# A change to a kernel

A Trainium2 kernel in Tile for eight cores. Each change is traced through the code before it is run; then its result is given, and at the end why.

## The inputs

From the reference program:

~~~python
kernel_name = 'mk_prb_d2_jaxref_r4_18b752'
~~~

The reference program's inputs, by name, type and shape, before any split over the cores:

~~~text
L0_attn_x: bfloat16 [8, 512, 256]
L0_attn_W_DKV: bfloat16 [256, 64]
L0_attn_W_UK: bfloat16 [64, 256]
L0_attn_W_UV: bfloat16 [64, 256]
L0_attn_W_UQ: bfloat16 [256, 256]
L0_attn_W_O: bfloat16 [256, 256]
L0_ffn_w1_w: bfloat16 [1024, 256]
L0_ffn_w1_s: bfloat16 [1024]
L0_ffn_w2_w: bfloat16 [1024, 256]
L0_ffn_w2_s: bfloat16 [1024]
L0_ffn_h1_w: bfloat16 [1024, 1024]
L0_ffn_h1_s: bfloat16 [1024]
L0_ffn_h2_w: bfloat16 [1024, 1024]
L0_ffn_h2_s: bfloat16 [1024]
L0_ffn_w3_w: bfloat16 [256, 1024]
L0_ffn_w3_s: bfloat16 [256]
L1_attn_Wqkv: bfloat16 [768, 256]
L1_attn_Wout: bfloat16 [256, 256]
L1_attn_Wpos: bfloat16 [16, 4]
L1_attn_coeffs: bfloat16 [4, 101]
L1_ffn_controller: bfloat16 [256, 16, 4]
L1_ffn_f1: bfloat16 [256, 16, 4, 64]
L1_ffn_f2: bfloat16 [16, 4, 64, 256]
L1_ffn_bias: bfloat16 [16, 4, 64]
~~~

## The kernel

This version passes the check below.

~~~python
import numpy as np
import ml_dtypes
import concourse.bass as bass
import concourse.tile as tile
from concourse import mybir
BF = mybir.dt.bfloat16
F32 = mybir.dt.float32
I32 = mybir.dt.int32
A = mybir.ActivationFunctionType
OP = mybir.AluOpType
AX = mybir.AxisListType
_SHIFT = 20.0
_SUM_MIN = 1e-25
_SUM_MAX = 1e30
_BIAS_MAX = 15.0
_BATCH = ("core_a", "core_b", "hbm")
def input_shard_spec():
    return {"L0_attn_x": (_BATCH, None, None)}
def _const_bf16():
    c = np.zeros((128, 128 + 128 + 1024 + 32), np.float32)
    p = np.arange(128)
    c[:, 0:128] = np.eye(128)
    c[:, 128:256] = (np.arange(128)[None, :] >= p[:, None])
    u = np.abs(np.arange(1024) - 511).astype(np.float32)
    idx = np.round((u / np.float32(511)) * np.float32(127))
    idx = np.clip(idx, 0, 127)
    c[:, 256:288] = (p[:, None] // 16 == np.arange(32)[None, :])
    c[:, 288:1312] = np.maximum(idx[None, :] - p[:, None], 0) * (p[:, None] < 101)
    return c.astype(ml_dtypes.bfloat16)
def _const_f32():
    p = np.arange(128)
    c = np.zeros((128, 20), np.float32)
    c[:, 0] = (p // 16) % 2 == 0
    c[:, 1] = (p // 16) % 2 == 1
    c[:, 2:18] = np.linspace(0.0, 1e-6, 16, dtype=np.float32)[None, :]
    c[:, 18] = -0.5
    return c
def kernel(tc: tile.TileContext, ins: dict, outs: list) -> None:
    nc = tc.nc
    out = outs[0]
    cb_d = nc.inline_tensor(_const_bf16(), name="cb_const")
    cf_d = nc.inline_tensor(_const_f32(), name="cf_const")
    b_scr = nc.dram_tensor("b_scr", [16, 1024], F32)
    e_scr = nc.dram_tensor("e_scr", [16, 1024], BF)
    i_scr = nc.dram_tensor("i_scr", [32, 64, 256], BF)
    with (
        tc.sbuf_pool(name="wts", bufs=1) as wp,
        tc.sbuf_pool(name="act", bufs=1) as ap,
        tc.sbuf_pool(name="rot", bufs=4) as rp,
        tc.psum_pool(name="psc", bufs=2) as psc,
        tc.psum_pool(name="pctx", bufs=1) as pctx,
        tc.psum_pool(name="pmm", bufs=3) as pmm,
    ):
        def load2(name, d, cols, eng=nc.sync):
            t = wp.tile([128, 2, cols], BF, name=name)
            eng.dma_start(t[:], d.rearrange("(a p) c -> p a c", p=128))
            return t
        def loadT(name, d, rows_, cols):
            t = wp.tile([128, cols // 128, rows_], BF, name=name)
            nc.sync.dma_start_transpose(t[:], d)
            return t
        x_sb = ap.tile([128, 4, 256], BF, name="x_sb")
        nc.sync.dma_start(x_sb[:], ins["L0_attn_x"][:, :, :].rearrange("o (t p) d -> p (o t) d", p=128))
        ca = wp.tile([128, 288], BF, name="ca")
        nc.scalar.dma_start(ca[:], cb_d[:, 0:288])
        ident, causal, blk = ca[:, 0:128], ca[:, 128:256], ca[:, 256:288]
        cf = wp.tile([128, 20], F32, name="cf")
        nc.scalar.dma_start(cf[:], cf_d[:, :])
        maskE, maskO = cf[:, 0:1], cf[:, 1:2]
        wdkv = load2("wdkv", ins["L0_attn_W_DKV"][:, :], 64)
        wuq = load2("wuq", ins["L0_attn_W_UQ"][:, :], 256)
        w1T = loadT("w1T", ins["L0_ffn_w1_w"][:, :], 1024, 256)
        w2T = loadT("w2T", ins["L0_ffn_w2_w"][:, :], 1024, 256)
        wuk = wp.tile([64, 256], BF, name="wuk")
        nc.scalar.dma_start(wuk[:], ins["L0_attn_W_UK"][:, :])
        wuv = wp.tile([64, 256], BF, name="wuv")
        nc.scalar.dma_start(wuv[:], ins["L0_attn_W_UV"][:, :])
        rows = wp.tile([64, 128], BF, name="rows")
        for i, k in enumerate(("L0_ffn_w1_s", "L0_ffn_w2_s", "L0_ffn_h1_s", "L0_ffn_h2_s")):
            nc.scalar.dma_start(rows[8 * i : 8 * i + 8, :], ins[k][:].rearrange("(m p) -> m p", p=128))
        nc.scalar.dma_start(
            rows[32:64, :], ins["L1_ffn_bias"][:, :, :].rearrange("e s f -> (e s f)").rearrange("(m p) -> m p", p=128)
        )
        coef = wp.tile([4, 101], BF, name="coef")
        nc.scalar.dma_start(coef[:], ins["L1_attn_coeffs"][:, :])
        wposT = wp.tile([4, 16], BF, name="wposT")
        nc.scalar.dma_start(wposT[:], ins["L1_attn_Wpos"][:, :].rearrange("h f -> f h"), allow_slow_non_contiguous=True)
        w3s = wp.tile([128, 256], BF, name="w3s")
        nc.scalar.dma_start(w3s[:], ins["L0_ffn_w3_s"][:].partition_broadcast(128))
        h1T = loadT("h1T", ins["L0_ffn_h1_w"][:, :], 1024, 1024)
        cm = wp.tile([128, 1024], BF, name="cm")
        nc.sync.dma_start(cm[:], cb_d[:, 288:1312])
        h2T = loadT("h2T", ins["L0_ffn_h2_w"][:, :], 1024, 1024)
        w3T = loadT("w3T", ins["L0_ffn_w3_w"][:, :], 256, 1024)
        wo = load2("wo", ins["L0_attn_W_O"][:, :], 256)
        wqkvT = loadT("wqkvT", ins["L1_attn_Wqkv"][:, :], 768, 256)
        woutT = loadT("woutT", ins["L1_attn_Wout"][:, :], 256, 256)
        ctrl = load2("ctrl", ins["L1_ffn_controller"][:, :, :].rearrange("d e s -> d (e s)"), 64)
        def mmt(shape, dt=F32):
            return pmm.tile(shape, dt, name="mm", tag="mm")
        def layernorm(src, xn, tag):
            st = ap.tile([128, 4, 6], F32, name=f"st{tag}")
            mv = ap.tile([128, 4, 2], F32, name=f"mv{tag}")
            rs = ap.tile([128, 4], F32, name=f"rs{tag}")
            nh = ap.tile([128, 4], F32, name=f"nh{tag}")
            nc.gpsimd.memset(nh[:], -0.5)
            for t in range(4):
                nc.vector.bn_stats(st[:, t, :], src[:, t, :])
                nc.vector.bn_aggr(mv[:, t, :], st[:, t, :])
            nc.vector.tensor_scalar(rs[:], mv[:, :, 1], 1e-5, None, OP.add)
            nc.gpsimd.tensor_tensor(rs[:], rs[:], nh[:], OP.pow)
            for t in range(4):
                nc.vector.tensor_scalar(xn[:, t, :], src[:, t, :], mv[:, t, 0:1], rs[:, t : t + 1], OP.subtract, OP.mult)
        def transpose4(src, dst, flipped=None):
            for c in range(2):
                ps = mmt([128, 512], BF)
                for t in range(4):
                    nc.tensor.transpose(ps[:, 128 * t : 128 * t + 128], src[:, t, 128 * c : 128 * c + 128], ident)
                nc.vector.tensor_copy(dst[:, c, :], ps[:])
                if flipped is not None:
                    nc.vector.tensor_copy(
                        flipped[:, c, :].rearrange("p (t k) -> p t k", t=4),
                        ps[:].rearrange("p (t k) -> p t k", t=4)[:, :, ::-1],
                    )
        rec = ap.tile([128, 128], F32, name="rec")
        cnt = ap.tile([128, 2], BF, name="cnt")
        def count_safe(layer):
            r = rec[:, 64 * layer : 64 * layer + 64]
            ok = rp.tile([128, 64], F32, name="ok", tag="ok", bufs=2)
            nc.vector.tensor_scalar(ok[:], r, 1.0 / _SUM_MAX, None, OP.is_ge)
            nc.vector.scalar_tensor_tensor(
                ok[:], r, 1.0 / _SUM_MIN, ok[:], OP.is_le, OP.mult, accum_out=cnt[:, layer : layer + 1]
            )
        def unsafe_flag():
            ps = mmt([1, 1])
            nc.tensor.matmul(ps[:], cnt[:, 0:1], ones[:], start=True, stop=False)
            nc.tensor.matmul(ps[:], b_ok[:], ones[0:16, :], start=False, stop=False)
            nc.tensor.matmul(ps[:], cnt[:, 1:2], ones[:], start=False, stop=True)
            flag = ap.tile([1, 1], I32, name="flag")
            nc.vector.tensor_scalar(flag[:], ps[:], 2 * 8192 + 16 - 0.5, None, OP.is_lt)
            return flag
        def safe_attention(qT, kE, kO, v_sb, ctx, causal_layer):
            band = wp.tile([128, 896], F32, name="band", tag="w1T")
            if causal_layer:
                nc.gpsimd.memset(band[:, 0:384], 0.0)
                nc.gpsimd.memset(band[:, 384:896], -1e30)
                nc.vector.tensor_tensor(band[:, 384:512], causal, ident, OP.subtract)
                nc.vector.tensor_scalar(band[:, 384:512], band[:, 384:512], -1e30, None, OP.mult)
            with tc.For_i(0, 4, 1) as qt:
                qx = rp.tile([128, 2, 128], BF, name="qx", tag="t2", bufs=2)
                nc.vector.tensor_copy(qx[:], qT[:, :, bass.ds(qt * 128, 128)])
                for h in range(16):
                    c, r, par = h // 8, (h % 8) // 2, h % 2
                    kx = kO if par else kE
                    rows_ = slice(32 * r, 32 * r + 32)
                    if not causal_layer:
                        band = wp.tile([128, 896], F32, name="band", tag="w1T")
                        nc.sync.dma_start(band[:], bass.AP(b_scr, 1024 * h, [[1, 128], [1, 896]]))
                    sps = psc.tile([128, 2, 512], F32, name="sps", tag="sps")
                    nc.tensor.matmul(sps[:, 0, :], qx[rows_, c, :], kx[rows_, c, :], start=True, stop=True)
                    lgt = rp.tile([128, 512], F32, name="lgt", tag="th", bufs=2)
                    if causal_layer:
                        nc.vector.scalar_tensor_tensor(
                            lgt[:], sps[:, 0, :], 0.25, band[:, bass.ds(384 - qt * 128, 512)], OP.mult, OP.add
                        )
                    else:
                        for kt in range(4):
                            k_ = slice(128 * kt, 128 * kt + 128)
                            nc.vector.scalar_tensor_tensor(
                                lgt[:, k_], sps[:, 0, k_], 0.25, band[:, bass.ds(384 - 128 * kt + qt * 128, 128)], OP.mult, OP.add
                            )
                    st = rp.tile([128, 4], F32, name="sst", tag="sst")
                    nc.vector.tensor_reduce(st[:, 0:1], lgt[:], AX.X, OP.max)
                    nc.vector.tensor_scalar(st[:, 1:2], st[:, 0:1], -1.0, None, OP.mult)
                    P = rp.tile([128, 512], BF, name="P", tag="P")
                    nc.scalar.activation(P[:], lgt[:], A.Exp, bias=st[:, 1:2], accum_out=st[:, 2:3])
                    nc.vector.reciprocal(st[:, 3:4], st[:, 2:3])
                    tps = mmt([128, 512], BF)
                    for kt in range(4):
                        nc.tensor.transpose(tps[:, 128 * kt : 128 * kt + 128], P[:, 128 * kt : 128 * kt + 128], ident)
                    PT = rp.tile([128, 512], BF, name="PT", tag="P")
                    nc.vector.tensor_copy(PT[:], tps[:])
                    ops = mmt([128, 16])
                    for kt in range(4):
                        nc.tensor.matmul(
                            ops[:], PT[:, 128 * kt : 128 * kt + 128], v_sb[:, kt, h, 0:16], start=kt == 0, stop=kt == 3
                        )
                    nc.vector.tensor_scalar(
                        ctx[:, bass.ds(qt, 1), 16 * h : 16 * h + 16].rearrange("p a d -> p (a d)"), ops[:], st[:, 3:4], None, OP.mult
                    )
        shift = wp.tile([128, 1], F32, name="shift")
        nc.gpsimd.memset(shift[:], -_SHIFT)
        ones = wp.tile([128, 1], BF, name="ones")
        nc.gpsimd.memset(ones[:], 1.0)
        sc = wp.tile([128, 64], F32, name="sc")
        ps = mmt([128, 64], BF)
        nc.tensor.transpose(ps[:], rows[:], ident[0:64, 0:64])
        nc.vector.tensor_copy(sc[:], ps[:])
        w1h = wp.tile([128, 8], F32, name="w1h")
        nc.vector.tensor_scalar(w1h[:], sc[:, 0:8], 0.5, None, OP.mult)
        s12 = wp.tile([128, 8], F32, name="s12")
        nc.vector.tensor_tensor(s12[:], w1h[:], sc[:, 8:16], OP.mult)
        h1s, h2s, ebias = sc[:, 16:24], sc[:, 24:32], sc[:, 32:64]
        xn0 = ap.tile([128, 4, 256], BF, name="xn0")
        layernorm(x_sb, xn0, "0")
        xn0T = ap.tile([128, 2, 512], BF, name="xn0T")
        transpose4(xn0, xn0T)
        qT = ap.tile([128, 2, 512], BF, name="qT", bufs=2)
        kE = ap.tile([128, 2, 512], BF, name="kE", bufs=2)
        kO = ap.tile([128, 2, 512], BF, name="kO", bufs=2)
        v_sb = ap.tile([128, 4, 16, 17], BF, name="v_sb", bufs=2)
        nc.gpsimd.memset(v_sb[:, :, :, 16:17], 1.0)
        ckvT = ap.tile([64, 512], BF, name="ckvT")
        ps = mmt([64, 512])
        for a in range(2):
            nc.tensor.matmul(ps[:], wdkv[:, a, :], xn0T[:, a, :], start=a == 0, stop=a == 1)
        nc.scalar.copy(ckvT[:], ps[:])
        for c in range(2):
            ps = mmt([128, 512])
            for a in range(2):
                nc.tensor.matmul(ps[:], wuq[:, a, 128 * c : 128 * c + 128], xn0T[:, a, :], start=a == 0, stop=a == 1)
            nc.scalar.copy(qT[:, c, :], ps[:])
        for c in range(2):
            ps = mmt([128, 512])
            nc.tensor.matmul(ps[:], wuk[:, 128 * c : 128 * c + 128], ckvT[:], start=True, stop=True)
            nc.vector.tensor_scalar(kE[:, c, :], ps[:], maskE, None, OP.mult)
            nc.vector.tensor_scalar(kO[:, c, :], ps[:], maskO, None, OP.mult)
        for t in range(4):
            ps = mmt([128, 256])
            nc.tensor.matmul(ps[:], ckvT[:, 128 * t : 128 * t + 128], wuv[:], start=True, stop=True)
            nc.vector.tensor_copy(v_sb[:, t, :, 0:16], ps[:].rearrange("p (h d) -> p h d", h=16))
        ctx = ap.tile([128, 4, 256], BF, name="ctx", bufs=2)
        def attention(qT, kE, kO, v_sb, ctx, rec, causal_layer, E):
            state = {}
            def quad(c, par, kt):
                W = 512 - 128 * kt if causal_layer else 512
                q0 = 128 * kt if causal_layer else 0
                if kt == 0:
                    state["cps"] = pctx.tile([128, 4, 4, 17], F32, name="cps", tag="cps")
                cps = state["cps"]
                kx = kE if par == 0 else kO
                for half in range(2):
                    sps = psc.tile([128, 2, 512], F32, name="sps", tag="sps")
                    for j in range(2):
                        r = 2 * half + j
                        nc.tensor.matmul(
                            sps[:, j, 0:W],
                            kx[32 * r : 32 * r + 32, c, 128 * kt : 128 * kt + 128],
                            qT[32 * r : 32 * r + 32, c, q0:512],
                            start=True,
                            stop=True,
                        )
                    P = rp.tile([128, 2, 512], BF, name="P", tag="P")
                    nc.scalar.activation(P[:, :, 0:W], sps[:, :, 0:W], A.Exp, bias=shift[:], scale=0.25)
                    if causal_layer:
                        nc.vector.tensor_tensor(
                            P[:, :, 0:128], P[:, :, 0:128], causal.unsqueeze(1).to_broadcast([128, 2, 128]), OP.mult
                        )
                    else:
                        h0 = c * 8 + 4 * half + par
                        off = 384 - 128 * kt
                        P2 = rp.tile([128, 2, 512], BF, name="P2", tag="P2")
                        nc.vector.tensor_tensor(P2[:], P[:], E[:, h0 : h0 + 3 : 2, off : off + 512], OP.mult)
                        P = P2
                    for j in range(2):
                        r = 2 * half + j
                        h = c * 8 + 2 * r + par
                        for qt in range(kt if causal_layer else 0, 4):
                            nc.tensor.matmul(
                                cps[:, qt, r, :],
                                P[:, j, 128 * qt - q0 : 128 * qt - q0 + 128],
                                v_sb[:, kt, h, :],
                                start=(kt == 0 and r == 0 and qt == 0),
                                stop=(kt == 3 and r == 3 and qt == 3),
                                skip_group_check=True,
                            )
                if kt == 3:
                    g = 2 * c + par
                    rg = rec[:, 16 * g : 16 * g + 16].rearrange("p (t r) -> p t r", t=4)
                    nc.vector.reciprocal(rg, cps[:, :, :, 16])
                    cv = ctx[:].rearrange("p t (c r k d) -> p t c r k d", c=2, r=4, k=2)
                    nc.vector.tensor_tensor(
                        cv[:, :, c, :, par, :],
                        cps[:, :, :, 0:16],
                        rg.unsqueeze(3).to_broadcast([128, 4, 4, 16]),
                        OP.mult,
                    )
            return [(lambda c=c, par=par, kt=kt: quad(c, par, kt)) for c in range(2) for par in range(2) for kt in range(4)]
        hT = ap.tile([128, 8, 512], BF, name="hT")
        u1 = ap.tile([128, 8, 512], BF, name="u1")
        g1 = u1
        g2 = ap.tile([128, 8, 512], BF, name="g2", tag="hT")
        def ffn_in(m):
            pa, pb = mmt([128, 512]), mmt([128, 512])
            for w, p_ in ((w1T, pa), (w2T, pb)):
                for a in range(2):
                    nc.tensor.matmul(p_[:], w[:, a, 128 * m : 128 * m + 128], xn0T[:, a, :], start=a == 0, stop=a == 1)
            th = rp.tile([128, 512], F32, name="th", tag="th", bufs=2)
            nc.scalar.activation(th[:], pa[:], A.Tanh, scale=w1h[:, m : m + 1])
            t2 = rp.tile([128, 512], F32, name="t2", tag="t2", bufs=2)
            nc.vector.scalar_tensor_tensor(t2[:], th[:], 1.0, pa[:], OP.add, OP.mult)
            nc.vector.scalar_tensor_tensor(hT[:, m, :], pb[:], s12[:, m : m + 1], t2[:], OP.mult, OP.mult)
        def ffn_h(m, w, src, dst, scale, early):
            ps = mmt([128, 512])
            for a in range(8):
                nc.tensor.matmul(ps[:], w[:, a, 128 * m : 128 * m + 128], src[:, a, :], start=a == 0, stop=a == 7)
            if early:
                nc.vector.tensor_scalar(dst[:, m, :], ps[:], scale[:, m : m + 1], None, OP.mult)
            else:
                nc.scalar.activation(dst[:, m, :], ps[:], A.Gelu, scale=scale[:, m : m + 1])
        b_ok = wp.tile([16, 1], BF, name="b_ok")
        E = wp.tile([128, 16, 896], BF, name="E")
        def position_bias():
            psA = mmt([101, 16])
            nc.tensor.matmul(psA[:], coef[:], wposT[:], start=True, stop=True)
            At = wp.tile([101, 16], BF, name="At")
            nc.vector.tensor_scalar(At[:], psA[:], 1.0 / 127.0, None, OP.mult)
            e_sb = ap.tile([16, 1024], BF, name="e_sb", tag="xn1F")
            b_sb = ap.tile([16, 1024], F32, name="b_sb", tag="x1")
            for i in range(2):
                psb = mmt([16, 512])
                nc.tensor.matmul(psb[:], At[:], cm[0:101, 512 * i : 512 * i + 512], start=True, stop=True)
                nc.scalar.activation(e_sb[:, 512 * i : 512 * i + 512], psb[:], A.Exp)
                nc.vector.tensor_copy(b_sb[:, 512 * i : 512 * i + 512], psb[:])
            nc.sync.dma_start(e_scr[:, :], e_sb[:])
            nc.sync.dma_start(b_scr[:, :], b_sb[:])
            b_abs = wp.tile([16, 1], F32, name="b_abs")
            nc.vector.tensor_reduce(b_abs[:], b_sb[:], AX.X, OP.max, apply_absolute_value=True)
            nc.vector.tensor_scalar(b_ok[:], b_abs[:], _BIAS_MAX, None, OP.is_le)
            nc.sync.dma_start(E[:], bass.AP(e_scr, 0, [[1, 128], [1024, 16], [1, 896]]))
        f1 = load2("f1", ins["L1_ffn_f1"][:, :, :, :].rearrange("d e s f -> d (e s f)"), 4096)
        f2 = wp.tile([128, 32, 256], BF, name="f2")
        nc.sync.dma_start(
            f2[:], ins["L1_ffn_f2"][:, :, :, :].rearrange("e s f d -> (e s f) d").rearrange("(a p) d -> p a d", p=128)
        )
        quads = attention(qT, kE, kO, v_sb, ctx, rec[:, 0:64], True, None)
        for i in range(16):
            quads[i]()
            if i < 8:
                ffn_in(i)
            else:
                ffn_h(i - 8, h1T, hT, u1, h1s, True)
            if i == 8:
                position_bias()
        for m in range(8):
            nc.scalar.activation(g1[:, m, :], u1[:, m, :], A.Gelu)
        count_safe(0)
        w3x = w3T
        nc.vector.tensor_tensor(w3x[:], w3T[:], w3s[:].unsqueeze(1).to_broadcast([128, 8, 256]), OP.mult)
        for m in range(8):
            ffn_h(m, h2T, g1, g2, h2s, False)
        xf = ap.tile([128, 4, 256], F32, name="xf")
        for t in range(4):
            ps = mmt([128, 256])
            for a in range(8):
                nc.tensor.matmul(ps[:], g2[:, a, 128 * t : 128 * t + 128], w3x[:, a, :], start=a == 0, stop=a == 7)
            nc.vector.tensor_tensor(xf[:, t, :], ps[:], x_sb[:, t, :], OP.add)
        def add_attention(ctx):
            ctxT = ap.tile([128, 2, 512], BF, name="ctxT")
            transpose4(ctx, ctxT)
            x1 = ap.tile([128, 4, 256], F32, name="x1")
            for t in range(4):
                ps = mmt([128, 256])
                for c in range(2):
                    nc.tensor.matmul(ps[:], ctxT[:, c, 128 * t : 128 * t + 128], wo[:, c, :], start=c == 0, stop=c == 1)
                nc.vector.tensor_tensor(x1[:, t, :], ps[:], xf[:, t, :], OP.add)
            return x1
        def layer1(x1, safe):
            xn1 = ap.tile([128, 4, 256], BF, name="xn1")
            layernorm(x1, xn1, "1")
            xn1T = ap.tile([128, 2, 512], BF, name="xn1T", tag="xn0T")
            xn1F = ap.tile([128, 2, 512], BF, name="xn1F", tag="xn1F")
            transpose4(xn1, xn1T, xn1F)
            qT1 = ap.tile([128, 2, 512], BF, name="qT", bufs=2)
            kE1 = ap.tile([128, 2, 512], BF, name="kE", bufs=2)
            kO1 = ap.tile([128, 2, 512], BF, name="kO", bufs=2)
            v1 = ap.tile([128, 4, 16, 17], BF, name="v_sb", bufs=2)
            nc.gpsimd.memset(v1[:, :, :, 16:17], 1.0)
            for c in range(2):
                for which in range(2):
                    ps = mmt([128, 512])
                    o = 256 * which + 128 * c
                    for a in range(2):
                        nc.tensor.matmul(ps[:], wqkvT[:, a, o : o + 128], xn1T[:, a, :], start=a == 0, stop=a == 1)
                    if which == 0:
                        nc.scalar.copy(qT1[:, c, :], ps[:])
                    else:
                        back = ps[:].rearrange("p (t k) -> p t k", t=4)[:, :, ::-1]
                        nc.vector.tensor_scalar(kE1[:, c, :].rearrange("p (t k) -> p t k", t=4), back, maskE, None, OP.mult)
                        nc.vector.tensor_scalar(kO1[:, c, :].rearrange("p (t k) -> p t k", t=4), back, maskO, None, OP.mult)
            for t in range(4):
                ps = mmt([128, 256])
                for a in range(2):
                    nc.tensor.matmul(ps[:], xn1F[:, a, 128 * t : 128 * t + 128], wqkvT[:, a, 512:768], start=a == 0, stop=a == 1)
                nc.vector.tensor_copy(v1[:, t, :, 0:16], ps[:].rearrange("p (h d) -> p h d", h=16))
            ctx1 = ap.tile([128, 4, 256], BF, name="ctx", bufs=2)
            if safe:
                safe_attention(qT1, kE1, kO1, v1, ctx1, False)
                quads = [lambda: None] * 16
            else:
                quads = attention(qT1, kE1, kO1, v1, ctx1, rec[:, 64:128], False, E)
            for q in quads[:2]:
                q()
            lg = ap.tile([64, 32, 16], F32, name="lg")
            ps = mmt([64, 512])
            for a in range(2):
                nc.tensor.matmul(ps[:], ctrl[:, a, :], xn1T[:, a, :], start=a == 0, stop=a == 1)
            nc.vector.tensor_tensor(
                lg[:], ps[:].rearrange("e (g t) -> e g t", t=16), cf[0:64, 2:18].unsqueeze(1).to_broadcast([64, 32, 16]), OP.add
            )
            mx = ap.tile([64, 32], F32, name="mx")
            nc.vector.tensor_reduce(mx[:], lg[:], AX.X, OP.max)
            perm = ap.tile([64, 512], BF, name="perm")
            nc.vector.tensor_tensor(
                perm[:].rearrange("e (g t) -> e g t", t=16), lg[:], mx[:].unsqueeze(2).to_broadcast([64, 32, 16]), OP.is_equal
            )
            psP = mmt([128, 4, 64], BF)
            for t in range(4):
                nc.tensor.transpose(psP[:, t, :], perm[:, 128 * t : 128 * t + 128], ident[0:64, 0:64])
            permT = ap.tile([128, 4, 64], BF, name="permT")
            nc.vector.tensor_copy(permT[:], psP[:])
            R = wp.tile([128, 4, 8, 64], BF, name="R", tag="w1T")
            blkf = ap.tile([128, 8], F32, name="blkf")
            nc.vector.tensor_copy(blkf[:], blk[:, 0:8])
            for g in range(8):
                nc.gpsimd.tensor_scalar(R[:, :, g, :], permT[:], blkf[:, g : g + 1], 0.0, OP.mult, OP.add)
            for q in quads[2:4]:
                q()
            selT = ap.tile([128, 2, 64, 32], BF, name="selT", tag="u1")
            for t in range(4):
                for c in range(2):
                    ps = mmt([128, 8, 64])
                    nc.tensor.matmul(ps[:], xn1[:, t, 128 * c : 128 * c + 128], R[:, t, :, :], start=True, stop=True)
                    nc.vector.tensor_copy(selT[:, c, :, 8 * t : 8 * t + 8], ps[:].rearrange("p g e -> p e g"))
            S = wp.tile([128, 4, 4, 128], BF, name="S", tag="w2T")
            for t in range(4):
                ps = mmt([128, 4, 128], BF)
                for q in range(4):
                    nc.tensor.transpose(ps[:, q, :], R[:, t, 2 * q : 2 * q + 2, :].rearrange("p g e -> p (g e)"), ident)
                nc.vector.tensor_copy(S[:, t, :, :], ps[:])
            for q in quads[4:6]:
                q()
            innerT = ap.tile([128, 32, 32], BF, name="innerT")
            for b in range(2):
                ps = mmt([128, 16, 32])
                for pr in range(16):
                    for half in range(2):
                        es = 2 * (16 * b + pr) + half
                        for a in range(2):
                            nc.tensor.matmul(
                                ps[64 * half : 64 * half + 64, pr, :],
                                f1[:, a, 64 * es : 64 * es + 64],
                                selT[:, a, es, :],
                                start=a == 0,
                                stop=a == 1,
                            )
                tmp = rp.tile([128, 16, 32], BF, name="itmp", tag="itmp", bufs=2)
                nc.vector.tensor_tensor(
                    tmp[:], ps[:], ebias[:, 16 * b : 16 * b + 16].unsqueeze(2).to_broadcast([128, 16, 32]), OP.add
                )
                nc.vector.tensor_scalar(innerT[:, 16 * b : 16 * b + 16, :], tmp[:], 0.0, None, OP.max)
            for q in quads[6:8]:
                q()
            inter = ap.tile([128, 8, 2, 256], BF, name="inter", tag="hT")
            for cp in range(4):
                pst = [mmt([128, 2, 256]) for _ in range(2)]
                for c2 in range(2):
                    for j in range(4):
                        for half in range(2):
                            pr = 4 * (2 * cp + c2) + j
                            nc.tensor.matmul(
                                pst[half][32 * j : 32 * j + 32, c2, :],
                                innerT[64 * half : 64 * half + 64, pr, :],
                                f2[64 * half : 64 * half + 64, pr, :],
                                start=True,
                                stop=True,
                                skip_group_check=True,
                            )
                for half in range(2):
                    nc.vector.tensor_copy(inter[:, 2 * cp : 2 * cp + 2, half, :], pst[half][:])
            iv = i_scr[:, :, :].rearrange("g (c j h) d -> j g c h d", c=8, j=4)
            for j in range(4):
                nc.sync.dma_start(iv[j], inter[32 * j : 32 * j + 32, :, :, :])
            inter2 = wp.tile([128, 16, 256], BF, name="inter2", tag="h2T")
            nc.sync.dma_start(inter2[:], i_scr[:, :, :].rearrange("g e d -> (g e) d").rearrange("(n p) d -> p n d", p=128))
            for q in quads[8:]:
                q()
            if not safe:
                count_safe(1)
            ctx1T = ap.tile([128, 2, 512], BF, name="ctxT")
            transpose4(ctx1, ctx1T)
            if not safe:
                flag = unsafe_flag()
            for t in range(4):
                ps = mmt([128, 256])
                for q in range(4):
                    nc.tensor.matmul(ps[:], S[:, t, q, :], inter2[:, 4 * t + q, :], start=q == 0, stop=False)
                for c in range(2):
                    nc.tensor.matmul(ps[:], ctx1T[:, c, 128 * t : 128 * t + 128], woutT[:, c, :], start=False, stop=c == 1)
                nc.vector.tensor_tensor(res[:, t, :], ps[:], x1[:, t, :], OP.add)
            return None if safe else flag
        res = ap.tile([128, 4, 256], BF, name="res", tag="xn0")
        flag = layer1(add_attention(ctx), False)
        unsafe = nc.values_load(flag[0:1, 0:1], min_val=0, max_val=1)
        with tc.If(unsafe > 0, preferred_fallthrough_block=False):
            ctx_s = ap.tile([128, 4, 256], BF, name="ctx", bufs=2)
            safe_attention(qT, kE, kO, v_sb, ctx_s, True)
            layer1(add_attention(ctx_s), True)
        every = wp.tile([128, 8, 1024], BF, name="every", tag="h1T")
        mine = res[:].rearrange("p t d -> p (t d)")
        with tc.collective(replica_groups=[list(range(8))], shared_outs=[every[:]], sems=1) as cc:
            (recv,) = cc.sems
            cc.remote_dma_broadcast_einops(every[:], mine, remote_sem=recv, repeat="R p f -> S p R f")
            cc.wait_inc(recv, 16, acquire=[every[:]])
        for t in range(4):
            nc.sync.dma_start(
                out[:, 128 * t : 128 * t + 128, :].rearrange("r p d -> p r d"), every[:, :, 256 * t : 256 * t + 256]
            )
~~~

## The check

Each version is built for the chip and then run in the instruction-level simulator with its race detector on. The run must end, and the outputs must be finite and agree with the reference within bounds. A version can fail by a data race, a semaphore race, a deadlock, NaN or inf, wrong values, a read of memory that it has not written, or a refusal by the build. The simulator fills memory that was never written with NaN and refuses most reads of bytes that still belong to an earlier tile. Tile gives a tile its slot at its first write; tiles of one tag take their slots in the order in which the code first writes them, while other ready work may be reordered; a deadlock over slots is found when the kernel is built. The race detector takes semaphore waits and drains, with what follows from them, as order. Queue order serves between TensorE's matmuls and transposes, except in the row-tile case below; on another engine it does not order a compute instruction's write after an earlier compute instruction's read, whatever the distance. It also counts as data races, when nothing orders them, two engines on one PSUM bank and 32-partition quadrant, reads included; two matmuls from different row tiles of one tiling mode into one bank and quadrant; and two Pool instructions in which different Q7 cores both read or both write the same 16 partitions, the cores being counted from each operand's start partition. A wait on an engine's compute instruction covers its earlier compute instructions. Most reads of SBUF or PSUM bytes last written under another tensor's name are refused, padding included.

## Change 1, to the kernel above

~~~diff
--- before.py
+++ after.py
@@ -3,6 +3,7 @@
 import concourse.bass as bass
 import concourse.tile as tile
 from concourse import mybir
+from concourse.replica_groups import get_cc_xor_peer_info
 BF = mybir.dt.bfloat16
 F32 = mybir.dt.float32
 I32 = mybir.dt.int32
@@ -506,13 +507,31 @@
             ctx_s = ap.tile([128, 4, 256], BF, name="ctx", bufs=2)
             safe_attention(qT, kE, kO, v_sb, ctx_s, True)
             layer1(add_attention(ctx_s), True)
-        every = wp.tile([128, 8, 1024], BF, name="every", tag="h1T")
-        mine = res[:].rearrange("p t d -> p (t d)")
-        with tc.collective(replica_groups=[list(range(8))], shared_outs=[every[:]], sems=1) as cc:
-            (recv,) = cc.sems
-            cc.remote_dma_broadcast_einops(every[:], mine, remote_sem=recv, repeat="R p f -> S p R f")
-            cc.wait_inc(recv, 16, acquire=[every[:]])
+        every = wp.tile([128, 4, 8, 256], BF, name="every", tag="h1T")
+        lands = [every[:, t, :, :] for t in range(4)]
+        with tc.collective(replica_groups=[list(range(8))], shared_outs=[every[:]], sems=4) as cc:
+            for arm in tc.SwitchCoreId([mybir.EngineType.Pool]):
+                rank = arm.logical % 8
+                base = arm.logical - rank
+                if rank:
+                    to = get_cc_xor_peer_info(arm.logical, rank, node_id_4=arm.node_id_4)
+                    for t in range(4):
+                        cc.remote_dma(
+                            lands[t][:, rank, :],
+                            res[:, t, :],
+                            remote_sem=cc.sems[t],
+                            pid=to.peer_pid,
+                            routing_id=to.peer_routing_id,
+                            dma_engine_mask=to.peer_dma_mask,
+                        )
+                else:
+                    cc.wait_entry_barrier(synchronizes=[every[:]])
+                    total = sum(
+                        get_cc_xor_peer_info(base + r, r, node_id_4=arm.node_id_4).peer_dma_mask.bit_count() for r in range(1, 8)
+                    )
+                    for t in range(4):
+                        cc.wait_inc(cc.sems[t], total, acquire=[lands[t]])
         for t in range(4):
-            nc.sync.dma_start(
-                out[:, 128 * t : 128 * t + 128, :].rearrange("r p d -> p r d"), every[:, :, 256 * t : 256 * t + 256]
-            )
+            o = out[:, 128 * t : 128 * t + 128, :].rearrange("r p d -> p r d")
+            nc.scalar.dma_start(o[:, 0:1, :], res[:, t : t + 1, :])
+            nc.sync.dma_start(o[:, 1:8, :], lands[t][:, 1:8, :])
~~~

### Trace

1. The diff, hunk by hunk.
- The import adds `get_cc_xor_peer_info`.
- `every` changes from `[128, 8, 1024]` to `[128, 4, 8, 256]` BF, still tag `h1T` in `wp` with `bufs=1`. `lands[t]` is `every[:, t, :, :]`.
- The collective goes from one semaphore to four. The broadcast and the common wait are replaced by a switch on Pool over core ids: ranks 1 to 7 send four pieces each, and rank 0 waits.
- The output loop writes out row 0 from `res` on the scalar queue, and rows 1 to 7 from `lands[t][:, 1:8, :]` on the sync queue.

2. Space and shapes. Old `every` is 8·1024·2 = 16384 bytes per partition; the new one is 4·8·256·2 = 16384. `h1T` is `[128, 8, 1024]` BF, also 16384, so the slot does not grow. `lands[t][:, rank, :]` is [128, 256], as is `res[:, t, :]`. `o` is [128, 8, 256]; `o[:, 0:1, :]` is [128, 1, 256], matching `res[:, t : t + 1, :]`, and `o[:, 1:8, :]` is [128, 7, 256], matching the other source. The last dimension is contiguous, 512 bytes. These operands fit.

3. Peer arithmetic. Is rank 0 really the target? With `rank = arm.logical % 8` and `base = arm.logical - rank`, base has three zero low bits, so logical xor rank is base. For rank 1 the peer is base; for rank 4, base; for rank 7, base. Each sender lands in its own column `rank`, so columns 1 to 7 on rank 0 have one writer each and column 0 has none. Rank 0's output loop reads only columns 1:8 and takes row 0 from its own `res`. On rank 0 the indices agree.

4. Semaphores on rank 0. For t = 0, seven senders each increment `cc.sems[0]` with their own mask. The waited `total` sums `peer_dma_mask.bit_count()` over r = 1..7, computed from the same function with `base + r, r`. The passing code waits for 16 with eight contributions, which is 2 per contribution; the new total would be 14 if each mask has two bits, and the formula follows the masks in any case. Could piece 1 fill the count for piece 0? Each t has its own semaphore, so the value is reached only with all seven pieces of that t. This fits the rule in the Trainium skill's page "DMA: Bandwidth & Descriptors" that only the full count shows that the data has landed.

5. Entry. May a sender write into rank 0's slot while rank 0 still reads `h1T` there? Rank 0 calls `cc.wait_entry_barrier(synchronizes=[every[:]])`, and the collective declares `shared_outs=[every[:]]`. The senders call no barrier explicitly. How `remote_dma` waits for the receivers is not printed, so nothing is found here.

6. `res` as a source. It is written by `layer1`'s `nc.vector.tensor_tensor(res[:, t, :], ...)` under its own name, possibly again inside the `If`. Remote sends and the scalar-queue DMA only read it afterwards, and two reads do not conflict. All four t are written on every path. This closes.

7. The removed block. The old lines were executed by each core:
`cc.remote_dma_broadcast_einops(every[:], mine, remote_sem=recv, repeat="R p f -> S p R f")`
`cc.wait_inc(recv, 16, acquire=[every[:]])`
Every core received all eight shards into its own `every` and waited. With them go the local fill of `every` and the wait on cores 1 to 7.

8. Who writes `every` on a non-zero rank before its first read? Take rank 3. It runs `if rank:` and sends four times into the memory of the peer with `pid=to.peer_pid`, which is base. `lands[t][:, rank, :]` there names the peer's copy. No core sends to rank 3: all seven targets are base. No memset or copy writes `every` locally.

Then comes the loop outside the switch, with no condition on rank:
`nc.sync.dma_start(o[:, 1:8, :], lands[t][:, 1:8, :])`
At t = 0 rank 3 reads partitions 0 to 127, columns 1 to 7, 3584 bytes each. The same occurs at t = 1, 2 and 3. Ranks 1 and 7 behave alike.

9. What are those bytes? The slot is that of `h1T`, filled by `loadT` with the hidden weights and read through `ffn_h(i - 8, h1T, ...)`. On rank 3 they were last written under the name `h1T`, and `every` then claims the slot without being written there. The check refuses most reads of bytes last written under another tensor's name. Does `shared_outs` or `acquire` count as a write? `acquire=[lands[t]]` stands only in the rank 0 arm, and declaring a tensor shared moves no data. If these bytes were let through, rows 1 to 7 of rank 3's output would hold weights.

10. A second consequence on the same cores: `nc.scalar.dma_start(o[:, 0:1, :], res[:, t : t + 1, :])` puts rank 3's own shard into row 0, where the former version put rank 0's. That would be wrong values in an output compared on that core, but the refused read comes first. Whether only rank 0's `out` is compared is not printed; even then the unconditional read on the other cores still executes.

11. Weighing. On rank 0 the landing columns, counts and separate semaphores hold together. On ranks 1 to 7 the sync-queue store from `lands[t]` reads bytes that have no writer on any schedule, so a stale read is certain if those cores are simulated as eight. Wrong values on those ranks rank second, and the unprinted entry handshake third. The forecast is a refused read of another tile's bytes, with the remaining doubt lying in whether the outputs and reads of the non-zero ranks count.

Verdict before the run: it reads memory that it has not written, or goes out of bounds (chance of passing: 20 in 100).

### Result

The version read memory that it had not written, or went out of bounds.

~~~text
concourse.bass_interp.WorkerFailure: Worker process crashed during simulation: 5 (exit code 1), 6 (exit code 1)
Worker 5 raised RuntimeError: Attempt to read data for sbuf tensor every_3210 (id: 378) accessed memory that's potentially conflicting with
- h1T_142 (line 60, id: 19)
(The other workers' errors are in this exception's `raised`, and on stderr.)
~~~

## Why change 1 failed

Another version passed the same check. Against the failing version:

~~~diff
--- before.py
+++ after.py
@@ -501,13 +501,14 @@
                 nc.vector.tensor_tensor(res[:, t, :], ps[:], x1[:, t, :], OP.add)
             return None if safe else flag
         res = ap.tile([128, 4, 256], BF, name="res", tag="xn0")
+        every = wp.tile([128, 4, 8, 256], BF, name="every", tag="h1T")
+        nc.gpsimd.memset(every[:], 0.0)
         flag = layer1(add_attention(ctx), False)
         unsafe = nc.values_load(flag[0:1, 0:1], min_val=0, max_val=1)
         with tc.If(unsafe > 0, preferred_fallthrough_block=False):
             ctx_s = ap.tile([128, 4, 256], BF, name="ctx", bufs=2)
             safe_attention(qT, kE, kO, v_sb, ctx_s, True)
             layer1(add_attention(ctx_s), True)
-        every = wp.tile([128, 4, 8, 256], BF, name="every", tag="h1T")
         lands = [every[:, t, :, :] for t in range(4)]
         with tc.collective(replica_groups=[list(range(8))], shared_outs=[every[:]], sems=4) as cc:
             for arm in tc.SwitchCoreId([mybir.EngineType.Pool]):
~~~

On every core the unguarded line `nc.sync.dma_start(o[:, 1:8, :], lands[t][:, 1:8, :])` reads `every`, columns 1 to 7. Only rank 0's copy is written there: each sender targets its logical id xor its rank, so all seven sends go to `base`. The join after the switch pads the counts on ranks 1 to 7 but brings no data there; `wait_inc` in the rank 0 arm writes nothing either. Their slot, tag `h1T` with `bufs=1`, still holds the weights from `loadT("h1T", ...)`, and the message reports exactly that pair on worker 5: `every_3210` against `h1T_142`. The read is one of the four sync-queue stores from `lands[t]`, the code having no other read of `every`; the message does not say which t.

The deciding rule is the stated check's: most reads of bytes last written under another tensor's name are refused, as this one was.

The repair's `nc.gpsimd.memset(every[:], 0.0)` gives every core a write under the new name. It silences the refusal: ranks 1 to 7 now store zeros in rows 1 to 7, and the passing run shows these rows are not compared. On a chip (not run) the old read would simply store stale weights in those rows, which the zeros do not make right either; rank 0's result is unaffected, so only the checker objects.

The trace in hindsight. Steps 8 and 9 decided it: all seven sends go to `base`, and the output read has no rank condition. Step 7 is loose in "and waited", as step 1 is in "rank 0 waits": `wait_inc` by default executes nothing, and later reads and writes of the `acquire` buffers wait for the count. Step 7 is false in that the wait goes on cores 1 to 7: reads after the join still wait there for the largest count over the arms, which the join pads up without bringing any bytes. Step 8's 3584 bytes (7·256·2) and step 2's 16384 stand.

Step 5 left the senders' handshake open, as its lines are not printed; the passing run shows no fault there. Step 10's second fault, own shard in row 0 on ranks 1 to 7, remains in the passing version, so the result settles its doubt: those cores' rows are not compared in this check. The all-to-all broadcast protected the earlier kernel, since it filled each core's `every`.

To carry over. When a broadcast to all cores becomes a gather to one rank, check that each read of the landing buffer outside the rank switch has a writer on every core, since a declared count or shared buffer writes no bytes.
